# A change to a kernel

A Trainium2 kernel in Tile for eight cores. Each change is traced through the code before it is run; then its result is given, and at the end why.

## The reference

~~~python
import numpy as np
import jax
import jax.numpy as jnp
def _softmax(x, axis=-1):
    return jax.nn.softmax(x, axis=axis)
def _gelu(x):
    return jax.nn.gelu(x, approximate=True)
def _silu(x):
    return jax.nn.silu(x)
def _sigmoid(x):
    return jax.nn.sigmoid(x)
def _layernorm(x, axis=-1, eps=1e-5):
    m = jnp.mean(x, axis=axis, keepdims=True)
    v = jnp.var(x, axis=axis, keepdims=True)
    return (x - m) / jnp.sqrt(v + eps)
def _scatter_add(tgt, idx, src, axis=0):
    return tgt.at[idx].add(src)
def _segment_sum(src, seg, n):
    return jax.ops.segment_sum(src, seg, n)
kernel_name = 'mk_adj_resnorm_d2_adj_128_c4228a'
def setup_float32(seed: int = 0):
    np.random.seed(seed)
    _w = jnp.asarray
    def _rec_inputs():
        import jax
        import jax.numpy as jnp
        _gk = jax.random.key(0)
        x = -0.000929 + 1 * jax.random.normal(jax.random.fold_in(_gk, 1), (8192, 128), jnp.float32)
        _w = (1.0 + jnp.arange(8192, dtype=jnp.float32)) ** -0.5
        _w = _w / _w.mean()
        _pij = jnp.clip(0.000976562 * _w[:, None] * _w[None, :], 0.0, 1.0)
        _a = jax.random.uniform(jax.random.fold_in(_gk, 2), (8192, 8192)) < _pij
        _a = jnp.logical_or(_a, jnp.eye(8192, dtype=bool))
        _af = _a.astype(jnp.float32)
        _af = _af * jax.random.uniform(jax.random.fold_in(_gk, 3), (8192, 8192), jnp.float32, 0.05, 1)
        adj = _af
        return x, adj
    x, adj = _rec_inputs()
    def _L0_gnn_setup():
        import jax, jax.numpy as jnp
        import numpy as np
        N = 8192
        H = 128
        key = jax.random.key(0)
        k_x, k_A, k_W = jax.random.split(key, 3)
        x = jax.random.normal(k_x, (N, H), dtype=jnp.float32)
        A = jax.random.uniform(k_A, (N, N), dtype=jnp.float32)
        alpha = jnp.array([0.5], dtype=jnp.float32)
        bound = 1.0 / np.sqrt(H)
        W = jax.random.uniform(k_W, (H, H), dtype=jnp.float32, minval=-bound, maxval=bound)
        b = jnp.zeros((H,), dtype=jnp.float32)
        t = jnp.zeros((1,), dtype=jnp.float32)
        return {'t': t, 'x': x, 'A': A, 'alpha': alpha, 'W': W, 'b': b}
    _L0_gnn_all = _L0_gnn_setup()
    _L0_gnn_in = {k: v for k, v in _L0_gnn_all.items() if k in ('t', 'alpha', 'W', 'b', )}
    del _L0_gnn_all
    def _L1_gnn_setup():
        import jax, jax.numpy as jnp
        import numpy as np
        MIN_NORM = 1e-15
        PROJ_EPS = 1e-05
        C = 1.0
        def artanh(x):
            x = jnp.clip(x, -1.0 + 1e-07, 1.0 - 1e-07)
            return 0.5 * (jnp.log1p(x) - jnp.log1p(-x))
        def logmap0(p, c):
            sqrt_c = c ** 0.5
            norm = jnp.maximum(jnp.linalg.norm(p, axis=-1, keepdims=True), MIN_NORM)
            return p * (artanh(sqrt_c * norm) / (sqrt_c * norm))
        def expmap0(u, c):
            sqrt_c = c ** 0.5
            norm = jnp.maximum(jnp.linalg.norm(u, axis=-1, keepdims=True), MIN_NORM)
            return jnp.tanh(sqrt_c * norm) * u / (sqrt_c * norm)
        def proj(x, c):
            norm = jnp.maximum(jnp.linalg.norm(x, axis=-1, keepdims=True), MIN_NORM)
            maxnorm = (1.0 - PROJ_EPS) / c ** 0.5
            return jnp.where(norm > maxnorm, x / norm * maxnorm, x)
        def dense_att(x, adj, w, b):
            d = x.shape[-1]
            s_left = x @ w[:d]
            s_right = x @ w[d:]
            score = jax.nn.sigmoid(s_left[:, None] + s_right[None, :] + b[0])
            return adj * score
        key = jax.random.key(0)
        k1, k2, k3, k4 = jax.random.split(key, 4)
        n, d = (8192, 128)
        x = jax.random.normal(k1, (n, d), jnp.float32) * 0.01
        adj = (jax.random.uniform(k2, (n, n), jnp.float32) < 0.005).astype(jnp.float32)
        std = 1.0 / np.sqrt(2 * d)
        w_par = jax.random.normal(k3, (2 * d,), jnp.float32) * std
        w_chi = jax.random.normal(k4, (2 * d,), jnp.float32) * std
        b_par = jnp.zeros((1,), jnp.float32)
        b_chi = jnp.zeros((1,), jnp.float32)
        return {'x': x, 'adj': adj, 'w_par': w_par, 'b_par': b_par, 'w_chi': w_chi, 'b_chi': b_chi}
    _L1_gnn_all = _L1_gnn_setup()
    _L1_gnn_in = {k: v for k, v in _L1_gnn_all.items() if k in ('w_par', 'b_par', 'w_chi', 'b_chi', )}
    del _L1_gnn_all
    return {
        "x": x,
        "adj": adj,
        "L0_gnn_t": _L0_gnn_in["t"],
        "L0_gnn_alpha": _L0_gnn_in["alpha"],
        "L0_gnn_W": _L0_gnn_in["W"],
        "L0_gnn_b": _L0_gnn_in["b"],
        "L1_gnn_w_par": _L1_gnn_in["w_par"],
        "L1_gnn_b_par": _L1_gnn_in["b_par"],
        "L1_gnn_w_chi": _L1_gnn_in["w_chi"],
        "L1_gnn_b_chi": _L1_gnn_in["b_chi"],
    }
def reference_float32(x, adj, L0_gnn_t, L0_gnn_alpha, L0_gnn_W, L0_gnn_b, L1_gnn_w_par, L1_gnn_b_par, L1_gnn_w_chi, L1_gnn_b_chi):
    import jax
    import jax.numpy as jnp
    def _L0_gnn_ref(t, x, A, alpha, W, b):
        import jax, jax.numpy as jnp
        import numpy as np
        N = 8192
        H = 128
        a = alpha[0]
        A_prime = a * A
        diag = jnp.diagonal(A_prime) + (1.0 - a)
        A_prime = A_prime.at[jnp.arange(N), jnp.arange(N)].set(diag)
        out_degree = A_prime.sum(axis=1)
        inv_deg = jnp.where(out_degree == 0.0, 0.0, 1.0 / out_degree)
        x = inv_deg[:, None] * A_prime @ x
        x = x @ W.T + b
        return jax.nn.relu(x)
    def _L1_gnn_ref(x, adj, w_par, b_par, w_chi, b_chi):
        import jax, jax.numpy as jnp
        import numpy as np
        MIN_NORM = 1e-15
        PROJ_EPS = 1e-05
        C = 1.0
        def artanh(x):
            x = jnp.clip(x, -1.0 + 1e-07, 1.0 - 1e-07)
            return 0.5 * (jnp.log1p(x) - jnp.log1p(-x))
        def logmap0(p, c):
            sqrt_c = c ** 0.5
            norm = jnp.maximum(jnp.linalg.norm(p, axis=-1, keepdims=True), MIN_NORM)
            return p * (artanh(sqrt_c * norm) / (sqrt_c * norm))
        def expmap0(u, c):
            sqrt_c = c ** 0.5
            norm = jnp.maximum(jnp.linalg.norm(u, axis=-1, keepdims=True), MIN_NORM)
            return jnp.tanh(sqrt_c * norm) * u / (sqrt_c * norm)
        def proj(x, c):
            norm = jnp.maximum(jnp.linalg.norm(x, axis=-1, keepdims=True), MIN_NORM)
            maxnorm = (1.0 - PROJ_EPS) / c ** 0.5
            return jnp.where(norm > maxnorm, x / norm * maxnorm, x)
        def dense_att(x, adj, w, b):
            d = x.shape[-1]
            s_left = x @ w[:d]
            s_right = x @ w[d:]
            score = jax.nn.sigmoid(s_left[:, None] + s_right[None, :] + b[0])
            return adj * score
        x_tangent = logmap0(x, C)
        adj_att_par = dense_att(x_tangent, adj, w_par, b_par)
        adj_att_chi = dense_att(x_tangent, adj.T, w_chi, b_chi)
        support_t = adj_att_chi @ x_tangent + adj_att_par @ x_tangent
        return proj(expmap0(support_t, C), C)
    x = _layernorm(x + _L0_gnn_ref(L0_gnn_t, x, adj, L0_gnn_alpha, L0_gnn_W, L0_gnn_b), axis=-1)
    x = _layernorm(x + _L1_gnn_ref(x, adj, L1_gnn_w_par, L1_gnn_b_par, L1_gnn_w_chi, L1_gnn_b_chi), axis=-1)
    return x
_drawn_inputs = setup_float32
def setup_float32(seed=0):
    import zlib
    import numpy as np
    out = dict(_drawn_inputs(seed))
    spreads = {'L0_gnn_b': (0.0, 0.1)}
    factors = {'L1_gnn_w_par': 3.801, 'L1_gnn_w_chi': 4.306}
    for name, (base, spread) in spreads.items():
        noise = np.random.default_rng([zlib.crc32(name.encode()), seed]).standard_normal(out[name].shape)
        drawn = base * np.exp(spread * noise) if base else spread * noise
        out[name] = jnp.asarray(drawn.astype(out[name].dtype))
    for name, factor in factors.items():
        out[name] = (out[name] * factor).astype(out[name].dtype)
    return out
def setup_inputs():
    return {k: jnp.asarray(v).astype(jnp.bfloat16) for k, v in setup_float32(0).items()}
def reference(**inputs):
    out = reference_float32(**{k: v.astype(jnp.float32) for k, v in inputs.items()})
    return jax.tree.map(lambda v: v.astype(jnp.bfloat16), out)
~~~

## The kernel

This version passes the check below.

~~~python
from concourse import mybir, bass
from concourse.masks import make_identity
AF = mybir.ActivationFunctionType
ALU = mybir.AluOpType
BF = mybir.dt.bfloat16
F32 = mybir.dt.float32
F16 = mybir.dt.float16
N = 8192
H = 128
NC = 8
RPC = N // NC
NQ = 4
QR = RPC // NQ
QT = QR // 128
HP = H + 4
def input_shard_spec():
    return {}
def kernel(tc, ins, outs):
    nc = tc.nc
    x, adj, out = ins["x"], ins["adj"], outs[0]
    groups = [list(range(NC))]
    with (
        tc.sbuf_pool(name="const", bufs=1) as cp,
        tc.sbuf_pool(name="early", bufs=1) as early,
        tc.sbuf_pool(name="small", bufs=1) as sm,
        tc.psum_pool(name="pt", bufs=2) as pt,
        tc.psum_pool(name="pl", bufs=1) as pl,
        tc.psum_pool(name="psm", bufs=3) as psm,
        tc.psum_pool(name="psup", bufs=1) as psup,
    ):
        pid = nc.sync.partition_id()
        row0 = nc.sync.snap(pid * RPC)
        ident = cp.tile([128, 128], BF, name="ident")
        make_identity(nc, ident[:])
        AT = cp.tile([128, N // 128, RPC], BF, name="AT")
        xo = cp.tile([128, RPC // 128, H], BF, name="xo")
        every = [cp.tile([128, NC, QT, HP], BF, name=f"every{q}") for q in range(NQ)]
        scol = [cp.tile([128, NC, QT, 2], F32, name=f"scol{q}") for q in range(NQ)]
        rowp = cp.tile([128, 2, RPC], F16, name="rowp")
        x1s = cp.tile([128, RPC // 128, H], BF, name="x1s")
        al = cp.tile([128, 1], BF, name="al")
        nc.scalar.dma_start(out=al[:], in_=ins["L0_gnn_alpha"][None, :].broadcast_to([128, 1]))
        wn = cp.tile([128, 128], BF, name="wn")
        nc.scalar.dma_start(out=wn[:], in_=ins["L0_gnn_W"][:, :])
        bb = cp.tile([128, H], BF, name="bb")
        nc.scalar.dma_start(out=bb[:], in_=ins["L0_gnn_b"][None, :].broadcast_to([128, H]))
        b2 = cp.tile([128, 2], BF, name="b2")
        nc.scalar.dma_start(out=b2[:, 0:1], in_=ins["L1_gnn_b_par"][None, :].broadcast_to([128, 1]))
        nc.scalar.dma_start(out=b2[:, 1:2], in_=ins["L1_gnn_b_chi"][None, :].broadcast_to([128, 1]))
        wv = cp.tile([128, 4], BF, name="wv")
        for k, nm in enumerate(("L1_gnn_w_par", "L1_gnn_w_chi")):
            nc.scalar.dma_start(out=wv[:, k : k + 1], in_=ins[nm][0:H][:, None])
            nc.scalar.dma_start(out=wv[:, 2 + k : 3 + k], in_=ins[nm][H : 2 * H][:, None])
        alf = cp.tile([128, 2], F32, name="alf")
        nc.vector.tensor_copy(alf[:, 0:1], al[:])
        nc.vector.tensor_scalar(alf[:, 1:2], al[:], -1.0, 1.0, op0=ALU.mult, op1=ALU.add)
        b2f = cp.tile([128, 2], F32, name="b2f")
        nc.vector.tensor_copy(b2f[:], b2[:])
        wl = cp.tile([128, 2, 128], BF, name="wl")
        for k in range(2):
            nc.vector.tensor_copy(wl[:, k, :], wv[:, k : k + 1].broadcast_to([128, 128]))
        pw = psm.tile([128, 128], BF, name="pw", tag="ps")
        nc.tensor.transpose(pw[:], wn[:], ident[:])
        wt = cp.tile([128, 128], BF, name="wt")
        nc.vector.tensor_copy(wt[:], pw[:])
        pexp = cp.tile([128, 2 * QT], F32, name="pexp")
        nc.gpsimd.memset(pexp[:, 0:QT], 0.5)
        nc.gpsimd.memset(pexp[:, QT : 2 * QT], -0.5)
        zero = cp.tile([128, 512], BF, name="zero")
        nc.vector.memset(zero[:], 0.0)
        sup = psup.tile([128, RPC // 128, H], F32, name="sup")
        supf = sup[:].rearrange("p a b -> p (a b)")
        for k in range(2):
            nc.tensor.matmul(supf[:, k * 512 : (k + 1) * 512], zero[:, 0:128], zero[:], start=True, stop=False, skip_group_check=True)
        NP = 4
        PC = N // NP
        def layer0(q, ph0, xa):
            i0 = q * QR
            P = pl.tile([128, QT, 256], F32, name="P", tag="P")
            for t in range(QT):
                r0 = i0 + t * 128
                for pc in range(NP):
                    nat = ph0.tile([128, PC], BF, name="nat", tag="nat", bufs=4)
                    nc.sync.dma_start(out=nat[:], in_=adj[bass.ds(row0 + r0, 128), pc * PC : (pc + 1) * PC])
                    if q == 0 and t == 0:
                        nj = PC // 128
                        nc.sync.dma_start(
                            out=xa[:, pc * nj : (pc + 1) * nj, 0:H],
                            in_=x[pc * PC : (pc + 1) * PC, :].rearrange("(t p) c -> p t c", p=128),
                        )
                        if pc == 0:
                            nc.sync.dma_start(out=xo[:], in_=x[bass.ds(row0, RPC), :].rearrange("(t p) c -> p t c", p=128))
                    for g in range(PC // 1024):
                        tp = pt.tile([128, 8, 128], BF, name="tp", tag="tp")
                        for j in range(8):
                            c = g * 1024 + j * 128
                            nc.tensor.transpose(tp[:, j, :], nat[:, c : c + 128], ident[:])
                        jt = (pc * PC + g * 1024) // 128
                        dst = AT[:, jt : jt + 8, r0 : r0 + 128]
                        if q == 0 and (pc * PC // 1024 + g) % 3 == 2:
                            nc.scalar.copy(dst, tp[:])
                        else:
                            nc.vector.tensor_copy(dst, tp[:])
                        for j in range(8):
                            nc.tensor.matmul(
                                P[:, t, 0 : H + 1],
                                AT[:, jt + j, r0 : r0 + 128],
                                xa[:, jt + j, 0 : H + 1],
                                start=(jt + j == 0 and t == 0),
                                stop=(jt + j == N // 128 - 1),
                                skip_group_check=True,
                            )
            ti = q * QT
            xq = xo[:, ti : ti + QT, :]
            xs = sm.tile([128, QT, H], F32, name="xs")
            nc.vector.tensor_scalar(xs[:], xq, alf[:, 1:2], None, op0=ALU.mult)
            z = sm.tile([128, QT, H], BF, name="z")
            nc.vector.scalar_tensor_tensor(z[:], P[:, :, 0:H], alf[:, 0:1], xs[:], op0=ALU.mult, op1=ALU.add)
            dg = sm.tile([128, 3, QT], F32, name="dg")
            nc.vector.tensor_scalar(dg[:, 0, :], P[:, :, H : H + 1].rearrange("p t o -> p (t o)"), alf[:, 0:1], alf[:, 1:2], op0=ALU.mult, op1=ALU.add)
            nc.vector.tensor_scalar(dg[:, 1, :], dg[:, 0, :], 0.0, None, op0=ALU.is_equal)
            nc.vector.tensor_tensor(dg[:, 2, :], dg[:, 0, :], dg[:, 1, :], op=ALU.add)
            nc.vector.reciprocal(dg[:, 2, :], dg[:, 2, :])
            nc.vector.tensor_tensor(dg[:, 2, :], dg[:, 2, :], dg[:, 1, :], op=ALU.subtract)
            pz = psm.tile([128, QR], BF, name="pz", tag="ps")
            for t in range(QT):
                nc.tensor.transpose(pz[:, t * 128 : (t + 1) * 128], z[:, t, :], ident[:])
            zT = sm.tile([128, QR], BF, name="zT")
            nc.vector.tensor_copy(zT[:], pz[:])
            pu = psm.tile([128, QT, H], F32, name="pu", tag="ps")
            for t in range(QT):
                nc.tensor.matmul(pu[:, t, :], zT[:, t * 128 : (t + 1) * 128], wt[:], start=True, stop=True)
            u = sm.tile([128, QT, H], F32, name="u")
            for t in range(QT):
                nc.vector.scalar_tensor_tensor(u[:, t, :], pu[:, t, :], dg[:, 2, t : t + 1], bb[:], op0=ALU.mult, op1=ALU.add)
            y = sm.tile([128, QT, H], F32, name="y")
            nc.vector.scalar_tensor_tensor(y[:], u[:], 0.0, xq, op0=ALU.max, op1=ALU.add)
            st = sm.tile([128, QT, 6], F32, name="st")
            mv = sm.tile([128, QT, 2], F32, name="mv")
            for t in range(QT):
                nc.vector.bn_stats(out=st[:, t, :], in_=y[:, t, :])
                nc.vector.bn_aggr(out=mv[:, t, :], in_=st[:, t, :])
            pw_in = sm.tile([128, 2, QT], F32, name="pw_in")
            var = mv[:, :, 1:2].rearrange("p t o -> p (t o)")
            nc.vector.tensor_scalar(pw_in[:, 0, :], var, float(H), 0.0, op0=ALU.mult, op1=ALU.add)
            nc.vector.tensor_scalar(pw_in[:, 1, :], var, 1e-5, None, op0=ALU.add)
            pr = sm.tile([128, 2, QT], F32, name="pr")
            nc.gpsimd.tensor_tensor(pr[:].rearrange("p a t -> p (a t)"), pw_in[:].rearrange("p a t -> p (a t)"), pexp[:], op=ALU.pow)
            nr = sm.tile([128, 4, QT], F32, name="nr")
            nc.vector.tensor_tensor(nr[:, 0, :], pr[:, 0, :], pr[:, 1, :], op=ALU.mult)
            nc.vector.tensor_scalar(nr[:, 0, :], nr[:, 0, :], 1e-15, None, op0=ALU.max)
            cl = sm.tile([128, QT], F32, name="cl")
            nc.vector.tensor_scalar(cl[:], nr[:, 0, :], 1.0 - 1e-7, None, op0=ALU.min)
            lg = sm.tile([128, 2, QT], F32, name="lg")
            nc.vector.tensor_scalar(lg[:, 0, :], cl[:], 1.0, None, op0=ALU.add)
            nc.vector.tensor_scalar(lg[:, 1, :], cl[:], -1.0, 1.0, op0=ALU.mult, op1=ALU.add)
            ll = sm.tile([128, 2, QT], F32, name="ll")
            nc.scalar.activation(ll[:], lg[:], AF.Ln)
            nc.vector.tensor_tensor(nr[:, 1, :], ll[:, 0, :], ll[:, 1, :], op=ALU.subtract)
            nc.vector.reciprocal(nr[:, 2, :], nr[:, 0, :])
            nc.vector.scalar_tensor_tensor(nr[:, 3, :], nr[:, 1, :], 0.5, nr[:, 2, :], op0=ALU.mult, op1=ALU.mult)
            ser = sm.tile([128, 3, QT], F32, name="ser")
            nc.vector.tensor_tensor(ser[:, 0, :], cl[:], cl[:], op=ALU.mult)
            nc.vector.tensor_scalar(ser[:, 1, :], ser[:, 0, :], 0.2, 1.0 / 3.0, op0=ALU.mult, op1=ALU.add)
            nc.vector.tensor_tensor(ser[:, 1, :], ser[:, 1, :], ser[:, 0, :], op=ALU.mult)
            nc.vector.tensor_scalar(ser[:, 1, :], ser[:, 1, :], 1.0, None, op0=ALU.add)
            nc.vector.tensor_tensor(ser[:, 1, :], ser[:, 1, :], nr[:, 3, :], op=ALU.subtract)
            nc.vector.tensor_scalar(ser[:, 2, :], cl[:], 0.03, None, op0=ALU.is_lt)
            nc.vector.tensor_tensor(ser[:, 1, :], ser[:, 1, :], ser[:, 2, :], op=ALU.mult)
            nc.vector.tensor_tensor(nr[:, 3, :], nr[:, 3, :], ser[:, 1, :], op=ALU.add)
            sc = sm.tile([128, QT], F32, name="sc")
            nc.vector.tensor_tensor(sc[:], nr[:, 3, :], pr[:, 1, :], op=ALU.mult)
            mine = sm.tile([128, QT, HP], BF, name="mine")
            for t in range(QT):
                nc.vector.tensor_scalar(mine[:, t, 0:H], y[:, t, :], mv[:, t, 0:1], sc[:, t : t + 1], op0=ALU.subtract, op1=ALU.mult)
                nc.vector.tensor_scalar(x1s[:, ti + t, :], y[:, t, :], mv[:, t, 0:1], pr[:, 1, t : t + 1], op0=ALU.subtract, op1=ALU.mult)
            px = psm.tile([128, QR], BF, name="px", tag="ps")
            for t in range(QT):
                nc.tensor.transpose(px[:, t * 128 : (t + 1) * 128], mine[:, t, 0:H], ident[:])
            xtT = sm.tile([128, QR], BF, name="xtT")
            nc.vector.tensor_copy(xtT[:], px[:])
            pc2 = psm.tile([128, QT, 2], F32, name="pc2", tag="ps")
            for t in range(QT):
                nc.tensor.matmul(pc2[:, t, :], xtT[:, t * 128 : (t + 1) * 128], wv[:, 2:4], start=True, stop=True)
            nc.vector.tensor_copy(mine[:, :, H : H + 2], pc2[:])
            nc.vector.tensor_tensor(mine[:, :, H + 2 : H + 4], pc2[:], mine[:, :, H : H + 2], op=ALU.subtract)
            prow = psm.tile([128, 2, QR], F32, name="prow", tag="ps")
            for k in range(2):
                nc.tensor.matmul(prow[:, k, :], wl[:, k, :], xtT[:], start=True, stop=True)
            for k in range(2):
                nc.vector.tensor_scalar(rowp[:, k, i0 : i0 + QR], prow[:, k, :], b2f[:, k : k + 1], None, op0=ALU.add)
            with tc.collective(replica_groups=groups, shared_outs=[every[q][:]], sems=1) as cc:
                (recv,) = cc.sems
                inc = cc.remote_dma_broadcast_einops(every[q][:], mine[:], remote_sem=recv, repeat="R p t f -> S p R t f")
                cc.wait_inc(recv, inc, acquire=[every[q][:]])
            nc.vector.tensor_tensor(scol[q][:], every[q][:, :, :, H : H + 2], every[q][:, :, :, H + 2 : H + 4], op=ALU.add)
        def job(qj, i0, i1, pool, tg, sb, cb):
            n = i1 - i0
            ev = every[qj]
            for R in range(NC):
                for t0 in range(0, QT, tg):
                    j0 = R * RPC + qj * QR + t0 * 128
                    ch = pool.tile([128, tg, n], BF, name="ch", tag="ch", bufs=cb)
                    nc.sync.dma_start(
                        out=ch[:],
                        in_=adj[j0 : j0 + tg * 128, bass.ds(row0 + i0, n)].rearrange("(t p) c -> p t c", p=128),
                    )
                    jt = j0 // 128
                    for k in range(2):
                        S = pool.tile([128, tg, n], BF, name="S", tag="S", bufs=sb)
                        for t in range(tg):
                            bias = scol[qj][:, R, t0 + t, k : k + 1]
                            nc.scalar.activation(S[:, t, :], rowp[:, k, i0:i1], AF.Sigmoid, bias=bias)
                        a = AT[:, jt : jt + tg, i0:i1] if k == 0 else ch[:]
                        nc.vector.tensor_tensor(S[:], S[:], a, op=ALU.mult)
                        for t in range(tg):
                            for ib in range(i0 // 128, i1 // 128):
                                c = ib * 128 - i0
                                nc.tensor.matmul(sup[:, ib, :], S[:, t, c : c + 128], ev[:, R, t0 + t, 0:H], start=False, stop=False, skip_group_check=True)
        def finish(q, pool):
            fin = pool.tile([128, NC, QT, H], BF, name="fin", tag="fin", bufs=2)
            ti = q * QT
            us = sm.tile([128, QT, H], F32, name="us")
            nc.vector.tensor_copy(us[:], sup[:, ti : ti + QT, :])
            st = sm.tile([128, QT, 6], F32, name="fst")
            mv = sm.tile([128, QT, 2], F32, name="fmv")
            for t in range(QT):
                nc.vector.bn_stats(out=st[:, t, :], in_=us[:, t, :])
                nc.vector.bn_aggr(out=mv[:, t, :], in_=st[:, t, :])
            n2 = sm.tile([128, 4, QT], F32, name="n2")
            mean = mv[:, :, 0:1].rearrange("p t o -> p (t o)")
            var = mv[:, :, 1:2].rearrange("p t o -> p (t o)")
            nc.vector.tensor_tensor(n2[:, 0, :], mean, mean, op=ALU.mult)
            nc.vector.tensor_tensor(n2[:, 0, :], n2[:, 0, :], var, op=ALU.add)
            nc.vector.tensor_scalar(n2[:, 0, :], n2[:, 0, :], float(H), 1e-30, op0=ALU.mult, op1=ALU.max)
            nc.gpsimd.tensor_tensor(n2[:, 1, :], n2[:, 0, :], pexp[:, 0:QT], op=ALU.pow)
            nc.scalar.activation(n2[:, 2, :], n2[:, 1, :], AF.Tanh)
            nc.vector.reciprocal(n2[:, 3, :], n2[:, 1, :])
            nc.vector.scalar_tensor_tensor(n2[:, 3, :], n2[:, 2, :], 1.0 - 1e-5, n2[:, 3, :], op0=ALU.min, op1=ALU.mult)
            y = sm.tile([128, QT, H], F32, name="fy")
            for t in range(QT):
                nc.vector.scalar_tensor_tensor(y[:, t, :], us[:, t, :], n2[:, 3, t : t + 1], x1s[:, ti + t, :], op0=ALU.mult, op1=ALU.add)
            st2 = sm.tile([128, QT, 6], F32, name="fst2")
            mv2 = sm.tile([128, QT, 2], F32, name="fmv2")
            for t in range(QT):
                nc.vector.bn_stats(out=st2[:, t, :], in_=y[:, t, :])
                nc.vector.bn_aggr(out=mv2[:, t, :], in_=st2[:, t, :])
            rs = sm.tile([128, 2, QT], F32, name="frs")
            nc.vector.tensor_scalar(rs[:, 0, :], mv2[:, :, 1:2].rearrange("p t o -> p (t o)"), 1e-5, None, op0=ALU.add)
            nc.gpsimd.tensor_tensor(rs[:, 1, :], rs[:, 0, :], pexp[:, QT : 2 * QT], op=ALU.pow)
            om = sm.tile([128, QT, H], BF, name="om")
            for t in range(QT):
                nc.vector.tensor_scalar(om[:, t, :], y[:, t, :], mv2[:, t, 0:1], rs[:, 1, t : t + 1], op0=ALU.subtract, op1=ALU.mult)
            with tc.collective(replica_groups=groups, shared_outs=[fin[:]], sems=1) as cc:
                (recv,) = cc.sems
                inc = cc.remote_dma_broadcast_einops(fin[:], om[:], remote_sem=recv, repeat="R p t f -> S p R t f")
                cc.wait_inc(recv, inc, acquire=[fin[:]])
            dst = out[:, :].rearrange("(r q t p) f -> q t p r f", r=NC, q=NQ, t=QT, p=128)
            for t in range(QT):
                nc.sync.dma_start(out=dst[q, t], in_=fin[:, :, t, :])
        with tc.sbuf_pool(name="ph0", bufs=1) as ph0:
            xa = ph0.tile([128, N // 128, H + 2], BF, name="xa")
            nc.gpsimd.memset(xa[:, :, H : H + 2], 1.0)
            for q in range(NQ):
                layer0(q, ph0, xa)
        job(0, 0, QR, early, 2, 3, 2)
        job(1, 0, 2 * QR, early, 2, 3, 2)
        job(2, 0, 3 * QR, early, 1, 3, 2)
        with tc.sbuf_pool(name="late", bufs=1, reuse_waits="tile") as late:
            job(3, 0, RPC, late, 1, 6, 6)
            finish(0, late)
            for q in range(NQ - 1):
                job(q, (q + 1) * QR, RPC, late, 1, 6, 6)
                finish(q + 1, late)
~~~

## The check

Each version is built for the chip and then run in the instruction-level simulator with its race detector on. The run must end, and the outputs must be finite and agree with the reference within bounds. A version can fail by a data race, a semaphore race, a deadlock, NaN or inf, wrong values, a read of memory that it has not written, or a refusal by the build. The simulator fills memory that was never written with NaN and refuses most reads of bytes that still belong to an earlier tile. Tile gives a tile its slot at its first write; tiles of one tag take their slots in the order in which the code first writes them, while other ready work may be reordered; a deadlock over slots is found when the kernel is built. The race detector takes semaphore waits and drains, with what follows from them, as order. Queue order serves between TensorE's matmuls and transposes, except in the row-tile case below; on another engine it does not order a compute instruction's write after an earlier compute instruction's read, whatever the distance. It also counts as data races, when nothing orders them, two engines on one PSUM bank and 32-partition quadrant, reads included; two matmuls from different row tiles of one tiling mode into one bank and quadrant; and two Pool instructions in which different Q7 cores both read or both write the same 16 partitions, the cores being counted from each operand's start partition. A wait on an engine's compute instruction covers its earlier compute instructions. Most reads of SBUF or PSUM bytes last written under another tensor's name are refused, padding included.

## Change 1, to the kernel above

~~~diff
--- before.py
+++ after.py
@@ -13,6 +13,7 @@
 QR = RPC // NQ
 QT = QR // 128
 HP = H + 4
+XP = 2 * H + 2
 def input_shard_spec():
     return {}
 def kernel(tc, ins, outs):
@@ -33,147 +34,164 @@
         ident = cp.tile([128, 128], BF, name="ident")
         make_identity(nc, ident[:])
         AT = cp.tile([128, N // 128, RPC], BF, name="AT")
-        xo = cp.tile([128, RPC // 128, H], BF, name="xo")
+        xo = cp.tile([128, NQ, QT, H], BF, name="xo")
         every = [cp.tile([128, NC, QT, HP], BF, name=f"every{q}") for q in range(NQ)]
         scol = [cp.tile([128, NC, QT, 2], F32, name=f"scol{q}") for q in range(NQ)]
         rowp = cp.tile([128, 2, RPC], F16, name="rowp")
         x1s = cp.tile([128, RPC // 128, H], BF, name="x1s")
         al = cp.tile([128, 1], BF, name="al")
-        nc.scalar.dma_start(out=al[:], in_=ins["L0_gnn_alpha"][None, :].broadcast_to([128, 1]))
         wn = cp.tile([128, 128], BF, name="wn")
-        nc.scalar.dma_start(out=wn[:], in_=ins["L0_gnn_W"][:, :])
         bb = cp.tile([128, H], BF, name="bb")
-        nc.scalar.dma_start(out=bb[:], in_=ins["L0_gnn_b"][None, :].broadcast_to([128, H]))
         b2 = cp.tile([128, 2], BF, name="b2")
-        nc.scalar.dma_start(out=b2[:, 0:1], in_=ins["L1_gnn_b_par"][None, :].broadcast_to([128, 1]))
-        nc.scalar.dma_start(out=b2[:, 1:2], in_=ins["L1_gnn_b_chi"][None, :].broadcast_to([128, 1]))
         wv = cp.tile([128, 4], BF, name="wv")
+        nc.gpsimd.dma_start(out=wn[:], in_=ins["L0_gnn_W"][:, :])
+        nc.gpsimd.dma_start(out=al[:], in_=ins["L0_gnn_alpha"][None, :].broadcast_to([128, 1]))
+        nc.gpsimd.dma_start(out=bb[:], in_=ins["L0_gnn_b"][None, :].broadcast_to([128, H]))
+        nc.gpsimd.dma_start(out=b2[:, 0:1], in_=ins["L1_gnn_b_par"][None, :].broadcast_to([128, 1]))
+        nc.gpsimd.dma_start(out=b2[:, 1:2], in_=ins["L1_gnn_b_chi"][None, :].broadcast_to([128, 1]))
         for k, nm in enumerate(("L1_gnn_w_par", "L1_gnn_w_chi")):
-            nc.scalar.dma_start(out=wv[:, k : k + 1], in_=ins[nm][0:H][:, None])
-            nc.scalar.dma_start(out=wv[:, 2 + k : 3 + k], in_=ins[nm][H : 2 * H][:, None])
+            nc.gpsimd.dma_start(out=wv[:, k : k + 1], in_=ins[nm][0:H][:, None])
+            nc.gpsimd.dma_start(out=wv[:, 2 + k : 3 + k], in_=ins[nm][H : 2 * H][:, None])
         alf = cp.tile([128, 2], F32, name="alf")
-        nc.vector.tensor_copy(alf[:, 0:1], al[:])
-        nc.vector.tensor_scalar(alf[:, 1:2], al[:], -1.0, 1.0, op0=ALU.mult, op1=ALU.add)
         b2f = cp.tile([128, 2], F32, name="b2f")
-        nc.vector.tensor_copy(b2f[:], b2[:])
         wl = cp.tile([128, 2, 128], BF, name="wl")
-        for k in range(2):
-            nc.vector.tensor_copy(wl[:, k, :], wv[:, k : k + 1].broadcast_to([128, 128]))
-        pw = psm.tile([128, 128], BF, name="pw", tag="ps")
-        nc.tensor.transpose(pw[:], wn[:], ident[:])
         wt = cp.tile([128, 128], BF, name="wt")
-        nc.vector.tensor_copy(wt[:], pw[:])
         pexp = cp.tile([128, 2 * QT], F32, name="pexp")
-        nc.gpsimd.memset(pexp[:, 0:QT], 0.5)
-        nc.gpsimd.memset(pexp[:, QT : 2 * QT], -0.5)
+        nc.gpsimd.memset(pexp[:], -0.5)
+        pexh = cp.tile([128, QT], F32, name="pexh")
+        nc.gpsimd.memset(pexh[:], 0.5)
         zero = cp.tile([128, 512], BF, name="zero")
         nc.vector.memset(zero[:], 0.0)
         sup = psup.tile([128, RPC // 128, H], F32, name="sup")
         supf = sup[:].rearrange("p a b -> p (a b)")
         for k in range(2):
             nc.tensor.matmul(supf[:, k * 512 : (k + 1) * 512], zero[:, 0:128], zero[:], start=True, stop=False, skip_group_check=True)
+        def constants():
+            nc.vector.tensor_copy(alf[:, 0:1], al[:])
+            nc.vector.tensor_scalar(alf[:, 1:2], al[:], -1.0, 1.0, op0=ALU.mult, op1=ALU.add)
+            nc.vector.tensor_copy(b2f[:], b2[:])
+            for k in range(2):
+                nc.vector.tensor_copy(wl[:, k, :], wv[:, k : k + 1].broadcast_to([128, 128]))
+            pw = psm.tile([128, 128], BF, name="pw", tag="ps")
+            nc.tensor.transpose(pw[:], wn[:], ident[:])
+            nc.vector.tensor_copy(wt[:], pw[:])
         NP = 4
         PC = N // NP
-        def layer0(q, ph0, xa):
+        def load_rows(q, t, pc, ph0):
+            nat = ph0.tile([128, PC], BF, name="nat", tag="nat", bufs=4)
+            src = adj[bass.ds(row0 + q * QR, QR), pc * PC : (pc + 1) * PC]
+            nc.sync.dma_start(out=nat[:], in_=src.rearrange("(p t) c -> t p c", t=QT)[t])
+            return nat
+        def load_x(xa, pc):
+            nk = PC // QR
+            nc.sync.dma_start(
+                out=xa[:, pc * nk : (pc + 1) * nk, 1 : 1 + 2 * H],
+                in_=x[pc * PC : (pc + 1) * PC, :].rearrange("(k p t) c -> p k (t c)", p=128, t=QT),
+            )
+        def layer0(q, ph0, xa, on_act, hook):
             i0 = q * QR
             P = pl.tile([128, QT, 256], F32, name="P", tag="P")
+            n = 0
             for t in range(QT):
                 r0 = i0 + t * 128
                 for pc in range(NP):
-                    nat = ph0.tile([128, PC], BF, name="nat", tag="nat", bufs=4)
-                    nc.sync.dma_start(out=nat[:], in_=adj[bass.ds(row0 + r0, 128), pc * PC : (pc + 1) * PC])
+                    nat = load_rows(q, t, pc, ph0)
                     if q == 0 and t == 0:
-                        nj = PC // 128
-                        nc.sync.dma_start(
-                            out=xa[:, pc * nj : (pc + 1) * nj, 0:H],
-                            in_=x[pc * PC : (pc + 1) * PC, :].rearrange("(t p) c -> p t c", p=128),
-                        )
-                        if pc == 0:
-                            nc.sync.dma_start(out=xo[:], in_=x[bass.ds(row0, RPC), :].rearrange("(t p) c -> p t c", p=128))
-                    for g in range(PC // 1024):
+                        load_x(xa, pc)
+                    for g in range(PC // RPC):
                         tp = pt.tile([128, 8, 128], BF, name="tp", tag="tp")
                         for j in range(8):
-                            c = g * 1024 + j * 128
-                            nc.tensor.transpose(tp[:, j, :], nat[:, c : c + 128], ident[:])
-                        jt = (pc * PC + g * 1024) // 128
+                            c = g * RPC + (j // 2) * QR + j % 2
+                            nc.tensor.transpose(tp[:, j, :], nat[:, c : c + QR - 1 : 2], ident[:])
+                        jt = (pc * PC) // 128 + g * 8
                         dst = AT[:, jt : jt + 8, r0 : r0 + 128]
-                        if q == 0 and (pc * PC // 1024 + g) % 3 == 2:
+                        if on_act(n):
                             nc.scalar.copy(dst, tp[:])
                         else:
                             nc.vector.tensor_copy(dst, tp[:])
+                        n += 1
                         for j in range(8):
+                            k, o = (jt + j) // 2, j % 2
                             nc.tensor.matmul(
-                                P[:, t, 0 : H + 1],
+                                P[:, t, o : o + H + 1],
                                 AT[:, jt + j, r0 : r0 + 128],
-                                xa[:, jt + j, 0 : H + 1],
+                                xa[:, k, o * (H + 1) : (o + 1) * (H + 1)],
                                 start=(jt + j == 0 and t == 0),
                                 stop=(jt + j == N // 128 - 1),
                                 skip_group_check=True,
                             )
+                    hook(t * NP + pc)
+            with tc.high_priority(offset=400):
+                chain0(q, P)
+        def chain0(q, P):
+            i0 = q * QR
             ti = q * QT
-            xq = xo[:, ti : ti + QT, :]
+            xq = xo[:, q, :, :]
             xs = sm.tile([128, QT, H], F32, name="xs")
             nc.vector.tensor_scalar(xs[:], xq, alf[:, 1:2], None, op0=ALU.mult)
             z = sm.tile([128, QT, H], BF, name="z")
-            nc.vector.scalar_tensor_tensor(z[:], P[:, :, 0:H], alf[:, 0:1], xs[:], op0=ALU.mult, op1=ALU.add)
-            dg = sm.tile([128, 3, QT], F32, name="dg")
-            nc.vector.tensor_scalar(dg[:, 0, :], P[:, :, H : H + 1].rearrange("p t o -> p (t o)"), alf[:, 0:1], alf[:, 1:2], op0=ALU.mult, op1=ALU.add)
-            nc.vector.tensor_scalar(dg[:, 1, :], dg[:, 0, :], 0.0, None, op0=ALU.is_equal)
-            nc.vector.tensor_tensor(dg[:, 2, :], dg[:, 0, :], dg[:, 1, :], op=ALU.add)
-            nc.vector.reciprocal(dg[:, 2, :], dg[:, 2, :])
-            nc.vector.tensor_tensor(dg[:, 2, :], dg[:, 2, :], dg[:, 1, :], op=ALU.subtract)
+            nc.vector.scalar_tensor_tensor(z[:], P[:, :, 1 : H + 1], alf[:, 0:1], xs[:], op0=ALU.mult, op1=ALU.add)
             pz = psm.tile([128, QR], BF, name="pz", tag="ps")
             for t in range(QT):
                 nc.tensor.transpose(pz[:, t * 128 : (t + 1) * 128], z[:, t, :], ident[:])
+            dg = sm.tile([128, 4, QT], F32, name="dg")
+            rs = sm.tile([128, QT, 2], F32, name="rs")
+            nc.vector.tensor_copy(rs[:], P[:, :, 0 : H + 2 : H + 1])
+            nc.vector.tensor_tensor(dg[:, 0, :], rs[:, :, 0], rs[:, :, 1], op=ALU.add)
             zT = sm.tile([128, QR], BF, name="zT")
             nc.vector.tensor_copy(zT[:], pz[:])
+            nc.vector.tensor_scalar(dg[:, 0, :], dg[:, 0, :], alf[:, 0:1], alf[:, 1:2], op0=ALU.mult, op1=ALU.add)
             pu = psm.tile([128, QT, H], F32, name="pu", tag="ps")
             for t in range(QT):
                 nc.tensor.matmul(pu[:, t, :], zT[:, t * 128 : (t + 1) * 128], wt[:], start=True, stop=True)
+            nc.vector.tensor_scalar(dg[:, 1, :], dg[:, 0, :], 0.0, None, op0=ALU.is_equal)
+            nc.vector.scalar_tensor_tensor(dg[:, 2, :], dg[:, 0, :], 0.0, dg[:, 0, :], op0=ALU.is_equal, op1=ALU.add)
+            nc.vector.reciprocal(dg[:, 2, :], dg[:, 2, :])
+            nc.vector.tensor_tensor(dg[:, 3, :], dg[:, 2, :], dg[:, 1, :], op=ALU.subtract)
             u = sm.tile([128, QT, H], F32, name="u")
             for t in range(QT):
-                nc.vector.scalar_tensor_tensor(u[:, t, :], pu[:, t, :], dg[:, 2, t : t + 1], bb[:], op0=ALU.mult, op1=ALU.add)
+                nc.vector.scalar_tensor_tensor(u[:, t, :], pu[:, t, :], dg[:, 3, t : t + 1], bb[:], op0=ALU.mult, op1=ALU.add)
             y = sm.tile([128, QT, H], F32, name="y")
-            nc.vector.scalar_tensor_tensor(y[:], u[:], 0.0, xq, op0=ALU.max, op1=ALU.add)
             st = sm.tile([128, QT, 6], F32, name="st")
             mv = sm.tile([128, QT, 2], F32, name="mv")
             for t in range(QT):
+                nc.vector.scalar_tensor_tensor(y[:, t, :], u[:, t, :], 0.0, xq[:, t, :], op0=ALU.max, op1=ALU.add)
+            for t in range(QT):
                 nc.vector.bn_stats(out=st[:, t, :], in_=y[:, t, :])
+            for t in range(QT):
                 nc.vector.bn_aggr(out=mv[:, t, :], in_=st[:, t, :])
             pw_in = sm.tile([128, 2, QT], F32, name="pw_in")
             var = mv[:, :, 1:2].rearrange("p t o -> p (t o)")
-            nc.vector.tensor_scalar(pw_in[:, 0, :], var, float(H), 0.0, op0=ALU.mult, op1=ALU.add)
+            nc.vector.tensor_scalar(pw_in[:, 0, :], var, float(H), 1e-30, op0=ALU.mult, op1=ALU.max)
             nc.vector.tensor_scalar(pw_in[:, 1, :], var, 1e-5, None, op0=ALU.add)
             pr = sm.tile([128, 2, QT], F32, name="pr")
             nc.gpsimd.tensor_tensor(pr[:].rearrange("p a t -> p (a t)"), pw_in[:].rearrange("p a t -> p (a t)"), pexp[:], op=ALU.pow)
-            nr = sm.tile([128, 4, QT], F32, name="nr")
-            nc.vector.tensor_tensor(nr[:, 0, :], pr[:, 0, :], pr[:, 1, :], op=ALU.mult)
-            nc.vector.tensor_scalar(nr[:, 0, :], nr[:, 0, :], 1e-15, None, op0=ALU.max)
+            nr = sm.tile([128, 3, QT], F32, name="nr")
             cl = sm.tile([128, QT], F32, name="cl")
-            nc.vector.tensor_scalar(cl[:], nr[:, 0, :], 1.0 - 1e-7, None, op0=ALU.min)
-            lg = sm.tile([128, 2, QT], F32, name="lg")
-            nc.vector.tensor_scalar(lg[:, 0, :], cl[:], 1.0, None, op0=ALU.add)
-            nc.vector.tensor_scalar(lg[:, 1, :], cl[:], -1.0, 1.0, op0=ALU.mult, op1=ALU.add)
+            nc.vector.tensor_tensor(nr[:, 0, :], pw_in[:, 0, :], pr[:, 0, :], op=ALU.mult)
+            nc.vector.tensor_tensor(nr[:, 1, :], nr[:, 0, :], pr[:, 1, :], op=ALU.mult)
+            nc.vector.tensor_scalar(cl[:], nr[:, 1, :], 1e-15, 1.0 - 1e-7, op0=ALU.max, op1=ALU.min)
             ll = sm.tile([128, 2, QT], F32, name="ll")
-            nc.scalar.activation(ll[:], lg[:], AF.Ln)
-            nc.vector.tensor_tensor(nr[:, 1, :], ll[:, 0, :], ll[:, 1, :], op=ALU.subtract)
-            nc.vector.reciprocal(nr[:, 2, :], nr[:, 0, :])
-            nc.vector.scalar_tensor_tensor(nr[:, 3, :], nr[:, 1, :], 0.5, nr[:, 2, :], op0=ALU.mult, op1=ALU.mult)
+            nc.scalar.activation(ll[:, 0, :], cl[:], AF.Ln, bias=1.0, scale=1.0)
+            nc.scalar.activation(ll[:, 1, :], cl[:], AF.Ln, bias=1.0, scale=-1.0)
+            for t in range(QT):
+                nc.vector.tensor_scalar(x1s[:, ti + t, :], y[:, t, :], mv[:, t, 0:1], pr[:, 1, t : t + 1], op0=ALU.subtract, op1=ALU.mult)
             ser = sm.tile([128, 3, QT], F32, name="ser")
+            msk = sm.tile([128, QT], mybir.dt.uint32, name="msk")
+            nc.vector.tensor_scalar(msk[:], cl[:], 0.03, None, op0=ALU.is_lt)
             nc.vector.tensor_tensor(ser[:, 0, :], cl[:], cl[:], op=ALU.mult)
             nc.vector.tensor_scalar(ser[:, 1, :], ser[:, 0, :], 0.2, 1.0 / 3.0, op0=ALU.mult, op1=ALU.add)
             nc.vector.tensor_tensor(ser[:, 1, :], ser[:, 1, :], ser[:, 0, :], op=ALU.mult)
-            nc.vector.tensor_scalar(ser[:, 1, :], ser[:, 1, :], 1.0, None, op0=ALU.add)
-            nc.vector.tensor_tensor(ser[:, 1, :], ser[:, 1, :], nr[:, 3, :], op=ALU.subtract)
-            nc.vector.tensor_scalar(ser[:, 2, :], cl[:], 0.03, None, op0=ALU.is_lt)
-            nc.vector.tensor_tensor(ser[:, 1, :], ser[:, 1, :], ser[:, 2, :], op=ALU.mult)
-            nc.vector.tensor_tensor(nr[:, 3, :], nr[:, 3, :], ser[:, 1, :], op=ALU.add)
+            nc.vector.scalar_tensor_tensor(ser[:, 2, :], ser[:, 1, :], 1.0, pr[:, 1, :], op0=ALU.add, op1=ALU.mult)
+            gh = sm.tile([128, QT], F32, name="gh")
+            nc.vector.tensor_scalar(gh[:], pr[:, 0, :], 0.5, None, op0=ALU.mult)
             sc = sm.tile([128, QT], F32, name="sc")
-            nc.vector.tensor_tensor(sc[:], nr[:, 3, :], pr[:, 1, :], op=ALU.mult)
+            for t in range(QT):
+                nc.vector.tensor_scalar(sc[:, t : t + 1], ll[:, 0, t : t + 1], ll[:, 1, t : t + 1], gh[:, t : t + 1], op0=ALU.subtract, op1=ALU.mult)
+            nc.vector.copy_predicated(sc[:], msk[:], ser[:, 2, :])
             mine = sm.tile([128, QT, HP], BF, name="mine")
             for t in range(QT):
                 nc.vector.tensor_scalar(mine[:, t, 0:H], y[:, t, :], mv[:, t, 0:1], sc[:, t : t + 1], op0=ALU.subtract, op1=ALU.mult)
-                nc.vector.tensor_scalar(x1s[:, ti + t, :], y[:, t, :], mv[:, t, 0:1], pr[:, 1, t : t + 1], op0=ALU.subtract, op1=ALU.mult)
             px = psm.tile([128, QR], BF, name="px", tag="ps")
             for t in range(QT):
                 nc.tensor.transpose(px[:, t * 128 : (t + 1) * 128], mine[:, t, 0:H], ident[:])
@@ -194,38 +212,37 @@
                 inc = cc.remote_dma_broadcast_einops(every[q][:], mine[:], remote_sem=recv, repeat="R p t f -> S p R t f")
                 cc.wait_inc(recv, inc, acquire=[every[q][:]])
             nc.vector.tensor_tensor(scol[q][:], every[q][:, :, :, H : H + 2], every[q][:, :, :, H + 2 : H + 4], op=ALU.add)
-        def job(qj, i0, i1, pool, tg, sb, cb):
-            n = i1 - i0
+        def load_cols(qj, R, i0, i1, ch):
+            j0 = R * RPC + qj * QR
+            nc.sync.dma_start(
+                out=ch,
+                in_=adj[j0 : j0 + QR, bass.ds(row0 + i0, i1 - i0)].rearrange("(p t) c -> p t c", t=QT),
+            )
+        def job(qj, i0, i1, cols, scores):
             ev = every[qj]
             for R in range(NC):
-                for t0 in range(0, QT, tg):
-                    j0 = R * RPC + qj * QR + t0 * 128
-                    ch = pool.tile([128, tg, n], BF, name="ch", tag="ch", bufs=cb)
-                    nc.sync.dma_start(
-                        out=ch[:],
-                        in_=adj[j0 : j0 + tg * 128, bass.ds(row0 + i0, n)].rearrange("(t p) c -> p t c", p=128),
-                    )
-                    jt = j0 // 128
-                    for k in range(2):
-                        S = pool.tile([128, tg, n], BF, name="S", tag="S", bufs=sb)
+                chs = cols(R)
+                jt = R * 8 + qj * QT
+                for k in range(2):
+                    S, tg = scores(R, k)
+                    for t0 in range(0, QT, tg):
+                        s = S[t0 // tg]
                         for t in range(tg):
-                            bias = scol[qj][:, R, t0 + t, k : k + 1]
-                            nc.scalar.activation(S[:, t, :], rowp[:, k, i0:i1], AF.Sigmoid, bias=bias)
-                        a = AT[:, jt : jt + tg, i0:i1] if k == 0 else ch[:]
-                        nc.vector.tensor_tensor(S[:], S[:], a, op=ALU.mult)
+                            nc.scalar.activation(s[:, t, :], rowp[:, k, i0:i1], AF.Sigmoid, bias=scol[qj][:, R, t0 + t, k : k + 1])
+                        a = AT[:, jt + t0 : jt + t0 + tg, i0:i1] if k == 0 else chs[:, t0 : t0 + tg, :]
+                        nc.vector.tensor_tensor(s, s, a, op=ALU.mult)
                         for t in range(tg):
                             for ib in range(i0 // 128, i1 // 128):
                                 c = ib * 128 - i0
-                                nc.tensor.matmul(sup[:, ib, :], S[:, t, c : c + 128], ev[:, R, t0 + t, 0:H], start=False, stop=False, skip_group_check=True)
+                                nc.tensor.matmul(sup[:, ib, :], s[:, t, c : c + 128], ev[:, R, t0 + t, 0:H], start=False, stop=False, skip_group_check=True)
         def finish(q, pool):
             fin = pool.tile([128, NC, QT, H], BF, name="fin", tag="fin", bufs=2)
             ti = q * QT
-            us = sm.tile([128, QT, H], F32, name="us")
-            nc.vector.tensor_copy(us[:], sup[:, ti : ti + QT, :])
             st = sm.tile([128, QT, 6], F32, name="fst")
             mv = sm.tile([128, QT, 2], F32, name="fmv")
             for t in range(QT):
-                nc.vector.bn_stats(out=st[:, t, :], in_=us[:, t, :])
+                nc.vector.bn_stats(out=st[:, t, :], in_=sup[:, ti + t, :])
+            for t in range(QT):
                 nc.vector.bn_aggr(out=mv[:, t, :], in_=st[:, t, :])
             n2 = sm.tile([128, 4, QT], F32, name="n2")
             mean = mv[:, :, 0:1].rearrange("p t o -> p (t o)")
@@ -233,21 +250,22 @@
             nc.vector.tensor_tensor(n2[:, 0, :], mean, mean, op=ALU.mult)
             nc.vector.tensor_tensor(n2[:, 0, :], n2[:, 0, :], var, op=ALU.add)
             nc.vector.tensor_scalar(n2[:, 0, :], n2[:, 0, :], float(H), 1e-30, op0=ALU.mult, op1=ALU.max)
-            nc.gpsimd.tensor_tensor(n2[:, 1, :], n2[:, 0, :], pexp[:, 0:QT], op=ALU.pow)
+            nc.gpsimd.tensor_tensor(n2[:, 1, :], n2[:, 0, :], pexh[:], op=ALU.pow)
             nc.scalar.activation(n2[:, 2, :], n2[:, 1, :], AF.Tanh)
             nc.vector.reciprocal(n2[:, 3, :], n2[:, 1, :])
             nc.vector.scalar_tensor_tensor(n2[:, 3, :], n2[:, 2, :], 1.0 - 1e-5, n2[:, 3, :], op0=ALU.min, op1=ALU.mult)
             y = sm.tile([128, QT, H], F32, name="fy")
             for t in range(QT):
-                nc.vector.scalar_tensor_tensor(y[:, t, :], us[:, t, :], n2[:, 3, t : t + 1], x1s[:, ti + t, :], op0=ALU.mult, op1=ALU.add)
+                nc.vector.scalar_tensor_tensor(y[:, t, :], sup[:, ti + t, :], n2[:, 3, t : t + 1], x1s[:, ti + t, :], op0=ALU.mult, op1=ALU.add)
             st2 = sm.tile([128, QT, 6], F32, name="fst2")
             mv2 = sm.tile([128, QT, 2], F32, name="fmv2")
             for t in range(QT):
                 nc.vector.bn_stats(out=st2[:, t, :], in_=y[:, t, :])
+            for t in range(QT):
                 nc.vector.bn_aggr(out=mv2[:, t, :], in_=st2[:, t, :])
             rs = sm.tile([128, 2, QT], F32, name="frs")
             nc.vector.tensor_scalar(rs[:, 0, :], mv2[:, :, 1:2].rearrange("p t o -> p (t o)"), 1e-5, None, op0=ALU.add)
-            nc.gpsimd.tensor_tensor(rs[:, 1, :], rs[:, 0, :], pexp[:, QT : 2 * QT], op=ALU.pow)
+            nc.gpsimd.tensor_tensor(rs[:, 1, :], rs[:, 0, :], pexp[:, 0:QT], op=ALU.pow)
             om = sm.tile([128, QT, H], BF, name="om")
             for t in range(QT):
                 nc.vector.tensor_scalar(om[:, t, :], y[:, t, :], mv2[:, t, 0:1], rs[:, 1, t : t + 1], op0=ALU.subtract, op1=ALU.mult)
@@ -255,20 +273,68 @@
                 (recv,) = cc.sems
                 inc = cc.remote_dma_broadcast_einops(fin[:], om[:], remote_sem=recv, repeat="R p t f -> S p R t f")
                 cc.wait_inc(recv, inc, acquire=[fin[:]])
-            dst = out[:, :].rearrange("(r q t p) f -> q t p r f", r=NC, q=NQ, t=QT, p=128)
-            for t in range(QT):
-                nc.sync.dma_start(out=dst[q, t], in_=fin[:, :, t, :])
+            dst = out[:, :].rearrange("(r q p t) f -> q p r (t f)", r=NC, q=NQ, t=QT, p=128)
+            nc.sync.dma_start(out=dst[q], in_=fin[:].rearrange("p r t f -> p r (t f)"))
+        def at_scratch(lo, cnt):
+            return AT[:, lo : lo + cnt, (NQ - 1) * QR : NQ * QR]
+        ch0 = [at_scratch(2 * R, 2) for R in range(NC)]
+        ch1 = [at_scratch(16 + 4 * R, 4).rearrange("p (t h) c -> p t h c", t=2) for R in range(NC)]
+        def cols0(R):
+            return ch0[R]
+        def scores0(R, k):
+            lo = 48 + 2 * ((2 * R + k) % 8)
+            return [at_scratch(lo, 2)], 2
+        def job1(qj):
+            ev = every[qj]
+            for R in range(NC):
+                jt = R * 8 + qj * QT
+                for k in range(2):
+                    for t in range(QT):
+                        lo = 48 + 2 * ((4 * R + 2 * k + t) % 8)
+                        s = at_scratch(lo, 2)
+                        nc.scalar.activation(s, rowp[:, k, 0 : 2 * QR].rearrange("p (h c) -> p h c", h=2), AF.Sigmoid, bias=scol[qj][:, R, t, k : k + 1])
+                        a = AT[:, jt + t, 0 : 2 * QR].rearrange("p (h c) -> p h c", h=2) if k == 0 else ch1[R][:, t]
+                        nc.vector.tensor_tensor(s, s, a, op=ALU.mult)
+                        for ib in range(4):
+                            nc.tensor.matmul(sup[:, ib, :], s[:, ib // 2, (ib % 2) * 128 : (ib % 2 + 1) * 128], ev[:, R, t, 0:H], start=False, stop=False, skip_group_check=True)
+        def load1(R):
+            j0 = R * RPC + QR
+            for t in range(QT):
+                nc.sync.dma_start(
+                    out=ch1[R][:, t],
+                    in_=adj[j0 : j0 + QR, bass.ds(row0, 2 * QR)].rearrange("(p t) (h c) -> t p h c", t=QT, h=2)[t],
+                )
+        def pool_job(qj, i0, i1, pool, tg, sb, cb):
+            n = i1 - i0
+            def cols(R):
+                ch = pool.tile([128, QT, n], BF, name="ch", tag="ch", bufs=cb)
+                load_cols(qj, R, i0, i1, ch[:])
+                return ch
+            def scores(R, k):
+                return [pool.tile([128, tg, n], BF, name="S", tag="S", bufs=sb)[:] for _ in range(QT // tg)], tg
+            job(qj, i0, i1, cols, scores)
+        none = lambda n: None
         with tc.sbuf_pool(name="ph0", bufs=1) as ph0:
-            xa = ph0.tile([128, N // 128, H + 2], BF, name="xa")
-            nc.gpsimd.memset(xa[:, :, H : H + 2], 1.0)
-            for q in range(NQ):
-                layer0(q, ph0, xa)
-        job(0, 0, QR, early, 2, 3, 2)
-        job(1, 0, 2 * QR, early, 2, 3, 2)
-        job(2, 0, 3 * QR, early, 1, 3, 2)
+            xa = ph0.tile([128, N // QR, XP], BF, name="xa")
+            nc.gpsimd.memset(xa[:, :, 0 : XP : XP - 1], 1.0)
+            def hook0(n):
+                if n == 3:
+                    nc.sync.dma_start(out=xo[:], in_=x[bass.ds(row0, RPC), :].rearrange("(q p t) c -> p q t c", p=128, t=QT))
+                    constants()
+            def hook1(n):
+                load_cols(0, n, 0, QR, ch0[n])
+            def hook2(n):
+                load1(n)
+            layer0(0, ph0, xa, lambda n: n % 5 in (1, 3), hook0)
+            layer0(1, ph0, xa, lambda n: n < 10 or n % 3 == 1, hook1)
+            job(0, 0, QR, cols0, scores0)
+            layer0(2, ph0, xa, lambda n: False, hook2)
+            job1(1)
+            layer0(3, ph0, xa, lambda n: False, none)
+        pool_job(2, 0, 3 * QR, early, 1, 3, 2)
         with tc.sbuf_pool(name="late", bufs=1, reuse_waits="tile") as late:
-            job(3, 0, RPC, late, 1, 6, 6)
+            pool_job(3, 0, RPC, late, 1, 6, 3)
             finish(0, late)
             for q in range(NQ - 1):
-                job(q, (q + 1) * QR, RPC, late, 1, 6, 6)
+                pool_job(q, (q + 1) * QR, RPC, late, 1, 6, 3)
                 finish(q + 1, late)
~~~

### Trace

1. Hunks in the diff's order:
 - `XP = 258`. `xo` becomes [128, NQ, QT, H].
 - Constant loads move to the gpsimd queue, and their vector and PE work moves into `constants()`.
 - `pexp` is all -0.5, and `pexh` is new.
 - `load_rows` and `load_x` use "(p t)" and "(k p t)" row orders.
 - The transposes in `layer0` take column step 2. The PSUM tile `P` is used over columns 0..129, with hooks and `on_act`.
 - `chain0` is split off under `high_priority`. It has new `rs`, `msk`, `gh`, Ln with bias and scale, and `copy_predicated`.
 - `load_cols`, `job` with callbacks, and `finish` reading `sup` directly with one output DMA.
 - `at_scratch`, `ch0`, `ch1`, `scores0`, `job1`, `load1`, `pool_job`.
 - A new order of jobs: job 0 and `job1` run between layer0 calls.

2. Constants. Does anything read `alf`, `wt`, `wl` or `b2f` before they are written? `hook0` calls `constants()` at n == 3, which is t=0, pc=3 of `layer0(0, ...)`. The first readers are in `chain0(0, P)`, traced after all eight hooks. `xo` is loaded in the same hook. Closed by `if n == 3:`.

3. Layer 0 columns. For g=0, j=0, c=0 and the slice is 0:255:2, which gives 128 columns 0,2,..,254. For g=1, j=7, c = 1024+768+1 = 1793 and the slice is 1793:2048:2, which gives 128 columns ending at 2047, inside PC = 2048. So AT index R*8 + 2*quarter + parity holds on partition p the node R*1024 + quarter*256 + 2p + parity. `load_x` puts the same node at `xa[p, k, 1 + t*128 ...]` with k = (jt+j)//2, 32 values of k. These match.

4. Ones columns. `0 : XP : XP - 1` gives columns 0 and 257. For o=0 the moving operand is columns 0..128 into P columns 0..128. For o=1 it is 129..257 into P columns 1..129. Features meet at 1..128, and the row sum is split between 0 and 129. Does column 129 start clean? `P` is 2*256*4 = 2048 bytes, one bank. The Trainium skill's PSUM page says a matmul that starts a group clears the written bits of the whole bank over the quadrants it writes, so the first touch of column 129, and all of t=1, overwrites. `rs` copies `0 : H + 2 : H + 1`, columns 0 and 129, and adds them. Correct.

5. The arithmetic of `chain0`. `pr[:,0]` = (H var)^-0.5, `nr0` = sqrt(H var), `nr1` = that times rstd, which is the norm. `sc` = (ln(1+cl) - ln(1-cl)) * 0.5 * `pr0` = artanh / sqrt(H var). The old form, artanh/norm*rstd, is the same number. The Ln scale and bias form 1-cl in one rounding, about 1.19e-7 at the clip, as before. The small-norm branch gives (1 + series)*rstd under `msk`, also equal. No fault.

6. Scratch in AT. `at_scratch` uses columns 768..1023: `ch0` rows 0..15, `ch1` rows 16..47, scores rows 48..63 in a ring of 8 pairs. `scores0` runs lo = 48 + 2*((2R+k)%8), 48 first and 62 at R=3, k=1, back to 48 at R=4. Reuse means a sigmoid overwriting bytes read by matmuls in one tile, whose accesses are tracked. `layer0(3)` writes these columns after `job1(1)` in code order. While they serve as scratch, real reads stay in columns 0..511 (`0:256`, `0 : 2 * QR`). Does any scratch read come before a write? `load_cols(0, n, ...)` for n=0..7 covers all `ch0`, and `load1(n)` covers all `ch1`.

7. Space. xa falls from 64*130*2 = 16640 to 32*258*2 = 16512 bytes. `early` rises from 2*2048+3*2048 = 10240 to 2*3072+3*1536 = 10752. `us` (1024) goes. `late` stays at ch 3*4096 = 12288, equal to 6*2048. The new tiles are tens of bytes. The net is a decrease.

8. `finish`: `bn_stats` and `scalar_tensor_tensor` read one PSUM operand, the rest in SBUF. `sup` banks hold ib 0..3 and 4..7, and matmuls of the next job in that bank are serialized against the reads by dependency tracking.

9. Order of the i index. AT for (q,t) is written at `r0 = i0 + t * 128`, from rows `"(p t) c -> t p c"`[t]. So AT column i0 + t*128 + p' is the core's node i0 + 2p' + t. `xtT[:, t * 128 : ...]` comes from `mine[:, t]`, whose partition p' is the same node, so `rowp[:, k, i0 + t*128 + p']` is node i0 + 2p' + t. `sup[:, 2q+t]` partition p' is the same node, as `x1s[:, ti + t]` and the output pattern "(r q p t) f" require. Is `ch` in that order as well?

10. `load_cols` reads `adj[j0 : j0 + QR, bass.ds(row0 + i0, i1 - i0)].rearrange("(p t) c -> p t c", t=QT)`. Rows are split by parity, but columns stay natural: `ch[p, t, c]` belongs to node i0 + c. For i0=0, position 1 in `rowp` is node 2 while `ch` position 1 is node 1. Position 128 is node 1 in `rowp` and node 128 in `ch`. Position 255 agrees (node 255), as does position 0. `nc.vector.tensor_tensor(s, s, a, op=ALU.mult)` multiplies them element by element, and the matmul takes `s[:, t, c : c + 128]` contiguously. Does a strided view restore the order anywhere? Not in `job`, nor in `job1`, where `"(h c)"` splits 512 into contiguous halves. `load1` uses `"(p t) (h c) -> t p h c"`, natural again. The old kernel had natural order on both sides, so the fault is new.

11. Effect. For k=1 nearly every node gets the transposed adjacency column of another node, self loops included, added to the correct k=0 part. The support's direction is then badly off. `finish` scales the support to about unit norm, while x1 has norm near 11.3, so the output error is about 0.06 to 0.09 per element against values near 1. That is many times bf16 rounding, though the exact bound is not printed. Everything stays finite.

12. Remaining: the psm tag order pz, pu, px, pc2, prow keeps three slots free to turn over. In `pool_job` the two S tiles are first written in list order. No cycle appears.

13. Ranking: the column order mismatch of `ch` against `rowp` and `sup` is certain on every schedule. No race, space or uninitialised read was found. The forecast is finite but wrong values, and the residual doubt is the looseness of the bound.

Verdict before the run: it gives wrong values (chance of passing: 12 in 100).

### Result

The version gave wrong values.

~~~text
AssertionError: relative error 7.916541e-02 > 2e-2
assert 0.07916540544692294 < 0.02
~~~

## Trying a fix

Step 10 found this fault, and step 11 its size: the 7.916541e-02 against 2e-2 fits the estimate of 0.06 to 0.09. A repair must give `rowp`, `ch` and the `sup` slices one node order for k=1, in `job` and `job1` alike, leaving k=0 as it is.

~~~diff
--- before.py
+++ after.py
@@ -207,5 +207,9 @@
                 nc.tensor.matmul(prow[:, k, :], wl[:, k, :], xtT[:], start=True, stop=True)
             for k in range(2):
-                nc.vector.tensor_scalar(rowp[:, k, i0 : i0 + QR], prow[:, k, :], b2f[:, k : k + 1], None, op0=ALU.add)
+                rdst, rsrc = rowp[:, k, i0 : i0 + QR], prow[:, k, :]
+                if k == 1:
+                    rdst = rdst.rearrange("p (c t) -> p t c", t=QT)
+                    rsrc = rsrc.rearrange("p (t c) -> p t c", t=QT)
+                nc.vector.tensor_scalar(rdst, rsrc, b2f[:, k : k + 1], None, op0=ALU.add)
             with tc.collective(replica_groups=groups, shared_outs=[every[q][:]], sems=1) as cc:
                 (recv,) = cc.sems
@@ -235,5 +239,7 @@
                             for ib in range(i0 // 128, i1 // 128):
                                 c = ib * 128 - i0
-                                nc.tensor.matmul(sup[:, ib, :], s[:, t, c : c + 128], ev[:, R, t0 + t, 0:H], start=False, stop=False, skip_group_check=True)
+                                o = c - 127 * (ib % 2)
+                                w = s[:, t, c : c + 128] if k == 0 else s[:, t, o : o + QR - 1 : 2]
+                                nc.tensor.matmul(sup[:, ib, :], w, ev[:, R, t0 + t, 0:H], start=False, stop=False, skip_group_check=True)
         def finish(q, pool):
             fin = pool.tile([128, NC, QT, H], BF, name="fin", tag="fin", bufs=2)
@@ -297,5 +303,7 @@
                         nc.vector.tensor_tensor(s, s, a, op=ALU.mult)
                         for ib in range(4):
-                            nc.tensor.matmul(sup[:, ib, :], s[:, ib // 2, (ib % 2) * 128 : (ib % 2 + 1) * 128], ev[:, R, t, 0:H], start=False, stop=False, skip_group_check=True)
+                            o = ib % 2
+                            w = s[:, ib // 2, o * 128 : (o + 1) * 128] if k == 0 else s[:, ib // 2, o : o + QR - 1 : 2]
+                            nc.tensor.matmul(sup[:, ib, :], w, ev[:, R, t, 0:H], start=False, stop=False, skip_group_check=True)
         def load1(R):
             j0 = R * RPC + QR
~~~

For k=1 `rowp` now holds natural node order, as `ch` does, and the step-2 slice hands the matmul nodes i0 + 2p + t, the order of `sup`. For ib odd, `o` is 1 past the quarter's start and the last column is 255, inside the tile. No tile grows and no instruction is added. The risks are a refusal of the strided stationary operand or a second numerical fault hidden by the first; both look small. Chance of passing: 88 in 100.

The patched version passed the check.

The pass confirms that k = 1 needed one node order in `rowp`, `ch` and the `sup` slices, and that the build takes the step-2 operand of the matmul. The patch cures the fault and keeps every part of the change, with no order added. Its three hunks were tested together only, so none is proven alone. No other place needs mending in the code shown. The patched version was not run on a chip.

## Why change 1 failed

The rule comes from the code: operands multiplied element by element must name the same node at each position, and the matmul's stationary columns must follow the rows of `sup`. Before the change, layer 0, the column loads and the output all took nodes in natural order, so contiguous slices agreed on both axes. A chip would compute the same wrong sums (not run); this follows from the code.

The trace in hindsight. The forecast was right, by the real cause. Steps 9 and 10 decided it: step 9 fixed the order of `rowp`, AT and `sup`, and step 10 found natural columns in `ch`. Step 11's error estimate covers the reported value.

Step 6 is false in "real reads stay in columns 0..511": `layer0(2, ...)` runs while its `hook2` fills `ch1`, and its matmuls read AT columns 512..767. The true bound is 767, still below the scratch at 768, so its conclusion stands.

The result settles the doubt about the bound, which is 2e-2. The failing run reached the comparison, and the patched version passed the whole check, in line with steps 6, 7 and 12 on races, space and slots.

To carry over. When a change permutes the order of nodes in a load, write down for every operand of each elementwise product and matmul which node each position holds, on both axes. Here the rows of `ch` were permuted and its columns were not.
